# A change to a kernel

A Trainium2 kernel in raw Bass. Each change is traced through the code before it is run; then its result is given, and at the end why.

## The inputs

From the reference program:

~~~python
kernel_name = 'mk_macaron_d1_jaxref_r8_aa1f4d'
~~~

The reference program's inputs, by name, type and shape:

~~~text
L0_attn_x: float32 [4, 512, 256]
L0_attn_W_in: float32 [256, 256]
L0_attn_W_out: float32 [256, 256]
L0_attn_log_A: float32 [32, 8]
L0_attn_W_dt: float32 [32, 256]
L0_attn_b_dt: float32 [32]
L0_ffn_gate_w: float32 [16, 256]
L0_ffn_gate_b: float32 [16]
L0_ffn_w1_shared: float32 [256, 176]
L0_ffn_w2_shared: float32 [176, 256]
L0_ffn_w3_shared: float32 [256, 176]
L0_ffn_w1_routed: float32 [16, 256, 176]
L0_ffn_w2_routed: float32 [16, 176, 256]
L0_ffn_w3_routed: float32 [16, 256, 176]
~~~

## The kernel

This version passes the check below. Parts that the changes do not touch are left out, as marked.

~~~python
import concourse.bass as bass
from concourse import mybir
from contextlib import ExitStack
import numpy as np
B, T, D = 4, 512, 256
H = 176
NE, TOPK = 16, 4
HEADS = 32
P = 128
N = B * T
NT = N // P
DC = D // P
HC = H // 2
HB = H - P
HD = P + 64
NSLOT_MAX = (N * TOPK + NE * (P - 1)) // P
UN = 4
NS = NSLOT_MAX
NT_TE = -(-NS // UN) * UN
STEPS = NT + NS
LAG_X, LAG_H, LAG_T, LAG_Y = 0, 1, 2, 4
PE_UN = 2 * UN
NHD = 4
DVE_UP = (0, 1, 2, 3, 15)
POOL_UP = tuple(e for e in range(NE) if e not in DVE_UP)
SH_ENDS, SH_ALL = 10, NT + 1
CHAIN_HIGHS = {2: (7, 8), 3: (9, 10), 4: (11, 12), 5: (13,), 6: (14,)}
TERMS = TOPK + 1
SCATTER = (1,)
LAG_S = 8
LOADS_AFTER = (1, 4, 7, 10, 13)
EPS = 1e-5
W13 = DC * 2 * H
W2C = 2 * D
WE = W13 + W2C
GS = 2 * H + NE
WSH = DC * GS + W2C
MCH = 256
NMC = N // MCH
MT = MCH // P
M_LAG = 4
MAMBA_E = 12
MW = 3 * DC * D
UP_AGAIN = [sum(e >= MAMBA_E for e in u) for u in (DVE_UP, POOL_UP)]
SET_SIGMOID, SET_SQRT, SET_LN_EXP, SET_SILU = 2, 3, 6, 18
C_ID, C_TOK, C_IE, C_J128, C_ONE, C_GB, C_MB = 0, 128, 144, 160, 176, 177, 193
NCST = C_MB + 4
H_TRI, H_ONE, H_I128, H_INS = 0, 128, 256, 384
NHCST = 384 + NT_TE
def build(nc, x_d, w13r_d, w2r_d, w13s_d, w2s_d, wm_d, cst_d, hcst_d, out_d):
    f32, f32r, f16, i32, u32 = (mybir.dt.float32, mybir.dt.float32r, mybir.dt.float16,
                                mybir.dt.int32, mybir.dt.uint32)
    ALU = mybir.AluOpType
    ACT = mybir.ActivationFunctionType
    AX = mybir.AxisListType
    ds = bass.ds
    ctx = ExitStack()
    with ctx:
        def sb(name, shape, dt=f32):
            return ctx.enter_context(nc.sbuf_tensor(name, shape, dt))
        def sem(name):
            return ctx.enter_context(nc.semaphore(name))
        xn_dram = nc.dram_tensor("xn_scratch", (N, D), f32, kind="Internal").ap()
        sh_dram = nc.dram_tensor("shared_scratch", (N, D), f32, kind="Internal").ap()
        ys_dram = nc.dram_tensor("ys_scratch", (NS * P, D), f32, kind="Internal").ap()
        yt_dram = [nc.dram_tensor(f"token_rows{f}", (N * TOPK, D), f32, kind="Internal").ap() for f in range(2)]
# ... lines 67 to 73 left out
        stage = [sb("stage0", [P, WSH]), sb("stage1", [P, WE])]
# ... lines 75 to 83 left out
        yb4 = yb + [stage[0][:, b * D:(b + 1) * D] for b in range(2)]
# ... lines 85 to 106 left out
        si = sb("si", [P, NT * TOPK], i32)
# ... lines 108 to 117 left out
        rowf = r1(880, 880 + NS)
        rawlg = r1(0, 256)
        gsum = r1(0, 256)
        gexc = r1(256, 512)
# ... lines 122 to 140 left out
        m_r = [ring_f[:, 1024 + b * 512:1024 + (b + 1) * 512] for b in range(2)]
        pb = [ctx.enter_context(nc.psum_tensor(f"bank{i}", [P, 512], f32)) for i in range(8)]
        q_xT, q_xp, q_z, q_y = pb[0:2], pb[2:5], pb[5:7], pb[7]
        p_xT, p_h, p_hT, p_y = pb[0:2], pb[2:4], pb[4:6], pb[6:8]
        p_xA, p_hA = pb[0:2] + pb[6:8], pb[2:6]
        p_hS, p_yS = [pb[7], pb[2], pb[4], pb[5]], [pb[6], pb[3]]
        p_sig, p_exc, p_slot = pb[1][:, 256:512], pb[1][:, 256:512], pb[1][:, 0:256]
        p_if4, p_rw = pb[1][:, 0:64], pb[1][:, 64:80]
        p_cnt, p_ntl, p_ctl = pb[1][:, 128:144], pb[1][:, 144:160], pb[1][:, 160:176]
        p_ctc = pb[1][:, 176:177]
        p_slotf, p_si, p_loi, p_hii = (pb[0][:, k * 64:(k + 1) * 64] for k in range(4))
        p_si, p_loi, p_hii = p_si.bitcast(i32), p_loi.bitcast(i32), p_hii.bitcast(i32)
        p_rank = [pb[1][:, 256 + b * NS:256 + (b + 1) * NS] for b in range(2)]
        p_pre, p_tot, p_tok, p_te = (pb[0][:, 0:NT * NE], pb[0][:, NT * NE:2 * NT * NE], pb[1][:, 0:NS],
                                     pb[1][0:1, 128:128 + NT_TE])
        s_cst = sem("constants_loaded")
        s_hcst = sem("half_constants_loaded")
        s_x = [sem(f"x_loaded{i}") for i in range(4)]
        s_wsh = sem("shared_up_loaded")
        s_wsd = sem("shared_down_loaded")
        s_cs = [sem(f"shared_fetched{b}") for b in range(4)]
        s_sw = [sem(f"shared_written{b}") for b in range(2)]
        s_hs = sem("shared_hidden_turned")
        s_we = [sem(f"experts_loaded{i}") for i in range(MAMBA_E // 2)]
        s_wf = [sem(f"late_expert_loaded{i}") for i in range(NE - MAMBA_E)]
        s_wm = sem("mamba_loaded")
# ... lines 167 to 189 left out
        s_y = sem("y_sums")
        s_yo = sem("y_out")
        s_yw = [sem(f"y_written{b}") for b in range(2)]
        s_sig = sem("sigmoid_ready")
        s_mem = sem("members_ready")
        s_cum = sem("counts_ready")
        s_pk = sem("picks_ready")
        s_pkb = sem("pick_tiles_ready")
        s_pka = sem("pick_slots_ready")
        s_pkd = sem("picks_used")
        s_te = sem("tile_ends_ready")
        s_ted = sem("tile_experts_summed")
        s_rt = sem("tile_experts_ready")
        s_ti = sem("token_indices_ready")
        s_cg = [[sem(f"combine_gathered{b}_{q}") for q in range(TOPK)] for b in range(4)]
        s_cd = sem("combined")
        s_ri = sem("row_indices_ready")
        s_ysc = [sem(f"y_scattered{b}") for b in range(4)]
        s_cr = [sem(f"token_rows_loaded{b}") for b in range(4)]
        s_dv = sem("dve_chain")
        s_fin = sem("layer_done")
        s_out = sem("out_written")
        m_s = {n: sem("m_" + n) for n in ("var", "ln", "r0", "scale", "xn", "xt", "xin", "xp", "xps", "z",
                                          "abs", "relu", "exp", "log", "sp", "a", "scan", "y", "res", "neg")}
        def tiles_of(k, ring):
            return -(-(NS - k) // ring)
        def highs(f, e):
            return e - NHD + 1 if f == 0 else NE - NHD + e - MAMBA_E + 1
        def term(f, t, q):
            pair = f * NT * TERMS + (t // 2) * 2 * TERMS
            return pair + (t % 2 * TERMS + q if tile_by_tile(f, t // 2) else 2 * q + t % 2) + 1
        def tile_by_tile(f, pair):
            return f == 1 or pair == NT // 2 - 1
        def staggered(stages):
            for s in range(NMC + M_LAG):
                for lag, stage_of in stages:
                    if 0 <= s - lag < NMC:
                        stage_of(s - lag)
        block = ctx.enter_context(nc.Block())
        def step(i, c, count, stages):
            for lag, stage in stages:
                if isinstance(i, int) and not 0 <= c - lag < count:
                    continue
                stage(i, c - lag)
        def pipeline(eng, count, stages, un=UN):
            last = max(lag for lag, _ in stages)
            depth = last + 2
            bodies = (count - depth) // un
            for c in range(depth):
                step(0, c, count, stages)
            with eng.Fori(0, bodies) as i:
                for c in range(depth, depth + un):
                    step(i, c, count, stages)
            for c in range(depth + bodies * un, count + last):
                step(0, c, count, stages)
        def picked(t):
            return SH_ENDS + (t + 1) * (SH_ALL - SH_ENDS) // NT
        @block.sync
        def _(sp):
# ... lines 249 to 256 left out
            def load_experts(g):
                e = slice(2 * g, 2 * g + 2)
                sp.dma_start(raw_routed[g][:, :, 1, 0:W13], w13r_d[e].rearrange("e p c -> p e c")).then_inc(s_we[g], 16)
                sp.dma_start(raw_routed[g][:, :, 1, W13:WE], w2r_d[e].rearrange("e p c -> p e c")
                             ).then_inc(s_we[g], 16)
            def load_late(e):
                lo = raw_routed[e // 2][:, e % 2, 1, :]
                sp.dma_start(lo[:, 0:W13], w13r_d[e]).then_inc(s_wf[e - MAMBA_E], 16)
                sp.dma_start(lo[:, W13:WE], w2r_d[e]).then_inc(s_wf[e - MAMBA_E], 16)
            def xn_out(f, t):
                sp.wait_ge(s_xn, f * NT + t + 1)
                sp.dma_start(xn_dram[t * P:(t + 1) * P, :], xg[t % UN]).then_inc(s_xw[t % UN], 16)
            def y_out(f, i, c):
                j = i * UN + c
                sp.wait_ge(s_yo, f * STEPS + NT + j + 1)
                sp.dma_start(ys_dram[ds(j * P, P), :], yb[c % 2]).then_inc(s_yw[c % 2], 16)
            def shared_out(f, t):
                sp.wait_ge(s_yo, f * STEPS + t + 1)
                sp.dma_start(sh_dram[t * P:(t + 1) * P, :], sh_out[t % 2]).then_inc(s_sw[t % 2], 16)
            def shared_in(f, t):
                if t >= 4:
                    sp.wait_ge(s_cd, term(f, t - 4, TERMS - 1))
                sp.dma_start(cg[t % 4][:, TOPK, :], sh_dram[t * P:(t + 1) * P, :]).then_inc(s_cs[t % 4], 16)
            def rows_in(f, t):
                if f in SCATTER:
                    sp.dma_start(cg[t % 4][:, 0:TOPK, :], yt_dram[f][t * P * TOPK:(t + 1) * P * TOPK, :]
                                 .rearrange("(p k) d -> p k d", k=TOPK)).then_inc(s_cr[t % 4], 16)
            for f in range(2):
                if f == 1:
                    sp.wait_ge(m_s["res"], NMC)
                for t in range(NT):
                    xn_out(f, t)
                    if f == 0 and t in LOADS_AFTER:
                        load_experts(LOADS_AFTER.index(t))
                if f == 0:
                    load_experts(len(LOADS_AFTER))
                for e in range(MAMBA_E, NE - 1):
                    load_late(e)
                for t in range(6):
                    shared_out(f, t)
                sp.wait_ge(s_ht, f * STEPS + 8)
                load_late(NE - 1)
                for t in range(6, NT):
                    shared_out(f, t)
                for k in range(UN if f not in SCATTER else 0):
                    y_out(f, 0, k)
                if f == 0:
                    if f in SCATTER:
                        sp.wait_ge(s_yo, NT + NS)
                        for b in range(4):
                            sp.wait_ge(s_ysc[b], 16 * tiles_of(b, 4))
                    sp.wait_ge(s_rt, 1)
                    sp.dma_start(stage[0][:, 0:1024], wm_d[:, 0:1024]).then_inc(s_wm, 16)
                    sp.dma_start(stage[1][:, 0:512], wm_d[:, 1024:MW]).then_inc(s_wm, 16)
                if f not in SCATTER:
                    with sp.Fori(1, NS // UN) as i:
                        for k in range(UN):
                            y_out(f, i, k)
                    for j in range(NS // UN * UN, NS):
                        y_out(f, 0, j)
                for b in range(2):
                    sp.wait_ge(s_sw[b], 16 * (NT // 2) * (f + 1))
                if f in SCATTER:
                    sp.wait_ge(s_yo, (f + 1) * STEPS)
                    for b in range(4):
                        sp.wait_ge(s_ysc[b], 16 * tiles_of(b, 4) * (SCATTER.index(f) + 1))
                for t in range(NT if f == 0 else 4):
                    shared_in(f, t)
                    rows_in(f, t)
            o_v = out_d.rearrange("(t p) d -> p t d", p=P)
            for t in range(NT):
                sp.wait_ge(s_cd, term(1, t, TERMS - 1))
                sp.dma_start(o_v[:, t:t + 1, :], xres[:, t:t + 1, :]).then_inc(s_out, 16)
                if t + 4 < NT:
                    shared_in(1, t + 4)
                    rows_in(1, t + 4)
            sp.wait_ge(s_out, 16 * NT)
        @block.gpsimd
        def _(pool):
            def low(e, rows, cols):
                return pool.tensor_tensor(w_routed[0:rows, e, 1, cols], raw_routed[e // 2][0:rows, e % 2, 1, cols],
                                          w_routed[0:rows, e, 0, cols].bitcast(f32), ALU.subtract)
            def low_expert(f, e):
                if f == 0 and e < NHD:
                    pool.wait_ge(s_whd, e + 1)
                else:
                    pool.wait_ge(s_whi, highs(f, e))
                low(e, P, slice(W13, WE)).then_inc(s_wlo, 1)
                if e in POOL_UP:
                    low(e, P, slice(0, W13)).then_inc(s_wlo, 1)
            def norm(f, t):
                if f == 0 and t in (0, 4):
                    pool.wait_ge(s_nm, t // 4 + 1)
                if f == 1 and t == 0:
                    pool.wait_ge(s_nm, 3)
                if f == 1 or t >= UN:
                    pool.wait_ge(s_xt, f * STEPS + t - UN + 1)
                    pool.wait_ge(s_xw[t % UN], 16 * (f * (NT // UN) + t // UN))
                pool.tensor_scalar(xg[t % UN], xres[:, t, :], rstd[:, t:t + 1], nmr[:, t:t + 1], ALU.mult, ALU.add
                                   ).then_inc(s_xn, 1)
            def gather(f, j):
                if j >= UN:
                    pool.wait_ge(s_xt, f * STEPS + NT + j - UN + 1)
                pool.indirect_dma_start(xg[j % UN], None, xn_dram,
                                        bass.IndirectOffsetOnAxis(ap=tokidx[:, j:j + 1], axis=0)
                                        ).then_inc(s_g[j % UN], 16)
            def scatter(f, j):
                pool.wait_ge(s_yo, f * STEPS + NT + j + 1)
                pool.indirect_dma_start(yt_dram[f], bass.IndirectOffsetOnAxis(ap=rowidx[:, j:j + 1], axis=0),
                                        yb4[j % 4], None, bounds_check=N * TOPK - 1, oob_is_err=False
                                        ).then_inc(s_ysc[j % 4], 16)
            def combine(f, t):
                if t >= 4:
                    pool.wait_ge(s_cd, term(f, t - 4, TERMS - 1))
                for q in range(TOPK):
                    n = t * TOPK + q
                    pool.indirect_dma_start(cg[t % 4][:, q, :], None, ys_dram,
                                            bass.IndirectOffsetOnAxis(ap=si[:, n:n + 1], axis=0)
                                            ).then_inc(s_cg[t % 4][q], 16)
            for f in range(2):
                for t in range(NT):
                    norm(f, t)
                for e in range(0 if f == 0 else MAMBA_E, NE):
                    low_expert(f, e)
                pool.wait_ge(s_ti, f + 1)
                for k in range(UN):
                    pool.wait_ge(s_xw[k], 16 * (NT // UN) * (f + 1))
                if f in SCATTER:
                    for j in range(NS + LAG_S):
                        if j < NS:
                            gather(f, j)
                        if j == LAG_S:
                            pool.wait_ge(s_ri, SCATTER.index(f) + 1)
                        if j >= LAG_S:
                            scatter(f, j - LAG_S)
                    continue
                for j in range(NS):
                    gather(f, j)
                for b in range(2):
                    pool.wait_ge(s_yw[b], 16 * tiles_of(b, 2) * (f + 1))
                for t in range(NT):
                    combine(f, t)
        @block.scalar
        def _(act):
            def table(n):
                act.add_instruction(mybir.InstLoadActFuncSet(
                    name=nc.get_next_instruction_name(), act_func_set_id=n, engine=mybir.EngineType.Activation))
            def high_up(f, e):
                if e < MAMBA_E:
                    act.wait_ge(s_we[e // 2], 32)
                else:
                    act.wait_ge(s_wf[e - MAMBA_E], 32 * (f + 1))
                if e == NE - 1:
                    act.wait_ge(s_ht, f * STEPS + NT - 2)
                act.activation(w_routed[:, e, 0, 0:W13], raw_routed[e // 2][:, e % 2, 1, 0:W13], ACT.Copy)
            def high_down(e):
                act.activation(w_routed[:, e, 0, W13:WE], raw_routed[e // 2][:, e % 2, 1, W13:WE], ACT.Copy
                               ).then_inc(s_whi, 1)
            def high_expert(f, e):
                high_up(f, e)
                high_down(e)
            def deviation(n, tt):
                act.wait_ge(s_ln, n + 1)
                act.activation(rstd[:, tt], rstd[:, tt], ACT.Sqrt).then_inc(s_sd, 1)
            def act_x(base):
                def stage(i, c):
                    n, b = base + i * UN + c, c % 2
                    act.wait_ge(s_xt, n + 1)
                    act.wait_ge(s_h, n - 1)
                    act.activation(xT[b][0], p_xT[b][:, 0:DC * P], ACT.Copy).then_inc(s_xhi, 1)
                return stage
            def act_ht(base):
                def stage(i, c):
                    n, b = base + i * UN + c, c % 2
                    act.wait_ge(s_ht, n + 1)
                    act.wait_ge(s_y, n - 1)
                    act.activation(hT[b][0], p_hT[b][:, 0:2 * P], ACT.Copy).then_inc(s_hhi, 1)
                return stage
            def act_first(base):
                def stage(i, c):
                    n, b = base + i * UN + c, c % 2
                    act.wait_ge(s_h, n + 1)
                    act.wait_ge(s_ht, n - 1)
                    act.activation(up[b], p_h[b][:, H:2 * H], ACT.Copy).then_inc(s_a, 1)
                return stage
            def act_slot_out(f, base):
                def stage(i, c):
                    b = c % 2
                    act.wait_ge(s_y, base + i * UN + c + 1)
                    if f in SCATTER:
                        if not (isinstance(i, int) and c < 4):
                            act.wait_ge(s_ysc[c % 4], 16 * (SCATTER.index(f) * tiles_of(c % 4, 4) + i + c // 4))
                        act.activation(yb4[c % 4], p_y[b][:, 0:D], ACT.Copy).then_inc(s_yo, 1)
                        return
                    if not (isinstance(i, int) and i * UN + c < 2):
                        act.wait_ge(s_yw[b], 16 * (f * tiles_of(b, 2) + i * (UN // 2) + c // 2))
                    act.activation(yb[b], p_y[b][:, 0:D], ACT.Copy).then_inc(s_yo, 1)
                return stage
            def act_silu(base):
                def stage(i, c):
                    act.wait_ge(s_m, base + i * UN + c + 1)
                    act.activation(hid[c % 2][:, 0:HD + HB], hid[c % 2][:, 0:HD + HB], ACT.Silu).then_inc(s_s, 1)
                return stage
            def xs_high(f, t):
                act.wait_ge(s_xt, f * STEPS + t + 1)
                if t >= 4:
                    act.wait_ge(s_h, f * STEPS + t - 3)
                act.activation(xT4[t % 4][0], p_xA[t % 4][:, 0:DC * P], ACT.Copy).then_inc(s_xhi, 1)
            def silu(f, t):
                act.wait_ge(s_h, f * STEPS + t + 1)
                act.activation(hidk[t], p_hA[t % 4][:, 0:H], ACT.Silu).then_inc(s_a, 1)
            def logits(f, t):
                act.wait_ge(s_h, f * STEPS + t + 1)
                act.activation(rawlg[:, t * NE:(t + 1) * NE], p_hA[t % 4][:, 2 * H:GS], ACT.Copy).then_inc(s_lg, 1)
            def copy_hidden(f, n):
                act.wait_ge(s_ht, f * STEPS + n + 1)
                if n >= 3:
                    act.wait_ge(s_y, f * STEPS + n - 2)
                act.activation(hTs[n % 3][0:HC, :], p_hS[n % 4][0:HC, 0:2 * P], ACT.Copy).then_inc(s_hs, 1)
            def evict(f, t):
                act.wait_ge(s_y, f * STEPS + t + 1)
                if t >= 2:
                    act.wait_ge(s_sw[t % 2], 16 * (f * (NT // 2) + t // 2))
                act.activation(sh_out[t % 2], p_yS[t % 2][:, 0:D], ACT.Copy, scale=0.5).then_inc(s_yo, 1)
            def shared_step(f, n):
                if n < NT:
                    copy_hidden(f, n)
                evict(f, n - 2)
            def scale_pick(f, t):
                act.wait_ge(s_pkb, f * NT + t + 1)
                if t >= 3:
                    act.wait_ge(s_pkd, f * NT + t - 2)
                act.activation(pickS[t % 3], pickB[t % 3], ACT.Copy, scale=cst[:, C_TOK + t:C_TOK + t + 1]
                               ).then_inc(s_pk, 1)
            table(SET_SQRT)
            for f in range(2):
# ... lines 493 to 543 left out
                if f == 0:
                    act.wait_ge(s_y, STEPS)
                    table(SET_LN_EXP)
                    act.activation(nega[:, :], cst[:, C_MB:C_MB + DC], ACT.Exp).then_inc(m_s["neg"], 1)
# ... lines 548 to 550 left out
                    def root(c):
                        tt = slice(c * MT, (c + 1) * MT)
                        act.wait_ge(m_s["var"], c + 1)
                        act.activation(rstd[:, tt], veps[:, tt], ACT.Ln).then_inc(m_s["ln"], 1)
                        act.wait_ge(m_s["ln"], c + 1)
                        act.activation(rstd[:, tt], rstd[:, tt], ACT.Exp, scale=-0.5).then_inc(m_s["r0"], 1)
                    def normalise(c):
                        act.wait_ge(m_s["scale"], c + 1)
                        if c >= 2:
                            act.wait_ge(m_s["xt"], c - 1)
                        for q in range(MT):
                            t = c * MT + q
                            last = act.activation(m_xn[c % 2][:, q, :], xres[:, t, :], ACT.Identity,
                                                  bias=nmr[:, t:t + 1], scale=rstd[:, t:t + 1])
                        last.then_inc(m_s["xn"], 1)
                    def x_in(c):
                        act.wait_ge(m_s["xt"], c + 1)
                        if c >= 2:
                            act.wait_ge(m_s["xp"], c - 1)
                        act.activation(m_xT[c % 2], q_xT[c % 2][:, :], ACT.Copy).then_inc(m_s["xin"], 1)
                    def xp_in(c):
                        act.wait_ge(m_s["xp"], c + 1)
                        if c >= 1:
                            act.wait_ge(m_s["z"], c)
                        act.activation(m_xp, q_xp[c % 3][:, :], ACT.Copy).then_inc(m_s["xps"], 1)
# ... lines 576 to 590 left out
                    def decay(c):
                        act.wait_ge(m_s["sp"], c + 1)
                        for q in range(DC):
                            qs = slice(q * MCH, (q + 1) * MCH)
                            last = act.activation(m_t[c % 2][:, qs], m_t[c % 2][:, qs], ACT.Exp,
                                                  scale=nega[:, q:q + 1])
                        last.then_inc(m_s["a"], 1)
# ... lines 598 to 600 left out
        def _(dve):
            chain = [0]
            def link(ins):
                chain[0] += 1
                ins.then_inc(s_dv, 1)
                dve.wait_ge(s_dv, chain[0])
            def mark(ins):
                chain[0] += 1
                ins.then_inc(s_dv, 1)
                return chain[0]
            def statistics(t):
                return dve.bn_stats(stats[:, t, :], xres[:, t, :])
            def variances(first, end):
                for t in range(first, end):
                    last = dve.bn_aggr(mv[:, t, :], stats[:, t, :])
                link(last)
                dve.tensor_scalar(rstd[:, first:end], mv[:, first:end, 1], EPS, None, ALU.add).then_inc(s_ln, 1)
            def scales(n, first, end):
                tt = slice(first, end)
                dve.wait_ge(s_sd, n + 1)
                link(dve.reciprocal(rstd[:, tt], rstd[:, tt]))
                dve.scalar_tensor_tensor(nmr[:, tt], mv[:, tt, 0], -1.0, rstd[:, tt], ALU.mult, ALU.mult
                                         ).then_inc(s_nm, 1)
            def dve_x(base):
                def stage(i, c):
                    b = c % 2
                    dve.wait_ge(s_xhi, base + i * UN + c + 1)
                    dve.tensor_tensor(xT[b][1], p_xT[b][:, 0:DC * P], xT[b][0].bitcast(f32),
                                      ALU.subtract).then_inc(s_xlo, 1)
                return stage
            def dve_ht(f):
                def stage(i, c):
                    b = c % 2
                    dve.wait_ge(s_hhi, f * NS + i * UN + c + 1)
                    dve.tensor_tensor(hT[b][1][:, 0:P], p_hT[b][:, 0:P], hT[b][0][:, 0:P].bitcast(f32), ALU.subtract)
                    rest = hT[b][0][64:P, P:2 * P]
                    dve.tensor_tensor(rest, p_hT[b][64:P, P:2 * P], rest.bitcast(f32), ALU.subtract).then_inc(s_hlo, 1)
                return stage
            def dve_product(base):
                def stage(i, c):
                    b = c % 2
                    dve.wait_ge(s_a, base + i * UN + c + 1)
                    dve.tensor_tensor(hid[b][:, HD:HD + HB], p_h[b][:, P:H], up[b][:, P:H], ALU.mult)
                    dve.tensor_tensor(hid[b][:, 0:H], p_h[b][:, 0:H], up[b], ALU.mult).then_inc(s_m, 1)
                return stage
            def xs_low(f, t):
                dve.wait_ge(s_xhi, f * STEPS + t + 1)
                dve.tensor_tensor(xT4[t % 4][1], p_xA[t % 4][:, 0:DC * P], xT4[t % 4][0].bitcast(f32), ALU.subtract
                                  ).then_inc(s_xlo, 1)
            def product(f, t):
                dve.wait_ge(s_a, f * STEPS + t + 1)
                dve.tensor_tensor(hidk[t], p_hA[t % 4][:, H:2 * H], hidk[t], ALU.mult).then_inc(s_m, 1)
            def high_expert(e):
                dve.wait_ge(s_we[e // 2], 32)
                dve.tensor_copy(w_routed[:, e, 0, 0:W13], raw_routed[e // 2][:, e % 2, 1, 0:W13])
                dve.tensor_copy(w_routed[:, e, 0, W13:WE], raw_routed[e // 2][:, e % 2, 1, W13:WE]
                                ).then_inc(s_whd, 1)
            def low_up(f, e):
                if f == 0 and e < NHD:
                    dve.wait_ge(s_whd, e + 1)
                else:
                    dve.wait_ge(s_whi, highs(f, e))
                up = slice(0, W13)
                dve.tensor_tensor(w_routed[:, e, 1, up], raw_routed[e // 2][:, e % 2, 1, up],
                                  w_routed[:, e, 0, up].bitcast(f32), ALU.subtract).then_inc(s_wla, 1)
# ... lines 666 to 686 left out
            def route_weights(f):
                v4 = v8[:, :, 0:TOPK]
                link(dve.tensor_reduce(wsum, v4, AX.X, ALU.add))
                link(dve.reciprocal(p_rw, wsum))
                dve.scalar_tensor_tensor(wk[:, :].rearrange("p (t k) -> p t k", k=TOPK), v4, 0.5,
                                         p_rw.unsqueeze(2).broadcast_to((P, NT, TOPK)), ALU.mult, ALU.mult)
            def route_slots(f):
# ... lines 694 to 717 left out
                for k in range(UN):
                    dve.wait_ge(s_xw[k], 16 * (NT // UN) * (f + 1))
                link(dve.tensor_tensor(prod, oh, sl.unsqueeze(2).broadcast_to((P, NT, TOPK, NE)), ALU.mult))
                link(dve.tensor_reduce(p_slotf, prod.rearrange("p t k e -> p (t k) e"), AX.X, ALU.add))
                dve.tensor_copy(si[:, :], p_slotf).then_inc(s_te, 1)
                link(dve.tensor_copy(p_si, p_slotf))
                dve.tensor_single_scalar(p_loi, p_si, P - 1, ALU.bitwise_and)
                link(dve.tensor_single_scalar(p_hii, p_si, 7, ALU.logical_shift_right))
            def pick(f, t):
                if t >= 3:
                    dve.wait_ge(s_pkd, f * NT + t - 2)
                q = slice(t * TOPK, (t + 1) * TOPK)
                dve.tensor_tensor(pickB[t % 3], hcst[:, H_INS:H_INS + NS].unsqueeze(1).broadcast_to((P, TOPK, NS)),
                                  p_hii[:, q].unsqueeze(2).broadcast_to((P, TOPK, NS)), ALU.is_equal).then_inc(s_pkb, 1)
                dve.tensor_tensor(pickA[t % 3], hcst[:, H_I128:H_I128 + P].unsqueeze(1).broadcast_to((P, TOPK, P)),
                                  p_loi[:, q].unsqueeze(2).broadcast_to((P, TOPK, P)), ALU.is_equal).then_inc(s_pka, 1)
            def route_end(f):
                dve.wait_ge(s_ted, f + 1)
                dve.wait_ge(s_pkd, (f + 1) * NT)
                dve.tensor_scalar(tokidx[:, :], p_tok, -1.0, 0.0, ALU.add, ALU.max).then_inc(s_ti, 1)
                dve.tensor_scalar(te[:, :], p_te, float(NE - 1), None, ALU.min).then_inc(s_rt, 1)
                if f in SCATTER:
                    link(dve.tensor_scalar(rowf, p_rank[0], -float(TOPK), None, ALU.add))
                    link(dve.scalar_tensor_tensor(rowf, p_rank[1], 2.0, rowf, ALU.mult, ALU.add))
                    dve.scalar_tensor_tensor(rowidx[:, :], p_tok, 4.0, rowf, ALU.mult, ALU.add).then_inc(s_ri, 1)
                for b in range(2):
                    dve.memset(hid[b][:, H:HD], 0.0)
                    dve.memset(hid[b][:, HD + HB:2 * P], 0.0)
            def combine(f, i, c):
                def add(q, b):
                    t = i * 4 + 2 * c + b
                    xr = xres[:, ds(t, 1), :].rearrange("p o d -> p (o d)")
                    buf = cg[2 * c + b]
                    if q:
                        pair = f * NT * TERMS + (i * 2 + c) * 2 * TERMS
                        dve.wait_ge(s_cd, pair + (b * TERMS + q if by_tile else 2 * (q - 1) + b + 1))
                    if q == 0:
                        dve.wait_ge(s_cs[2 * c + b], 16 * (f * (NT // 4) + i + 1))
                        dve.tensor_tensor(xr, xr, buf[:, TOPK, :], ALU.add).then_inc(s_cd, 1)
                    else:
                        if f not in SCATTER:
                            dve.wait_ge(s_cg[2 * c + b][q - 1], 16 * (f * (NT // 4) + i + 1))
                        elif q == 1:
                            dve.wait_ge(s_cr[2 * c + b], 16 * (SCATTER.index(f) * (NT // 4) + i + 1))
                        dve.scalar_tensor_tensor(xr, buf[:, q - 1, :], wk[:, ds(t * TOPK + q - 1, 1)], xr,
                                                 ALU.mult, ALU.add).then_inc(s_cd, 1)
                by_tile = f == 1 or tile_by_tile(f, i * 2 + c)
                if by_tile:
                    for b in range(2):
                        for q in range(TERMS):
                            add(q, b)
                else:
                    for b in range(2 if f not in SCATTER else 0):
                        dve.wait_ge(s_cg[2 * c + b][TOPK - 1], 16 * (f * (NT // 4) + i + 1))
                    for q in range(TERMS):
                        for b in range(2):
                            add(q, b)
            def quarter(q):
                dve.wait_ge(s_x[q], 16)
                for t in range(4 * q, 4 * q + 4):
                    last = statistics(t)
                return last
            def shared_up():
                dve.wait_ge(s_shi, 1)
                up = slice(0, DC * GS)
                dve.tensor_tensor(w_shared[:, 1, up], raw_shared[:, 1, up], w_shared[:, 0, up].bitcast(f32),
                                  ALU.subtract).then_inc(s_slo, 1)
            for f in range(2):
                base = f * STEPS
                if f == 0:
                    link(quarter(0))
# ... lines 789 to 825 left out
                else:
                    newton = [0]
                    def combined(c):
                        combine(0, c // 2, c % 2)
                        dve.wait_ge(s_cd, term(0, c * MT + 1, TERMS - 1))
                        for t in range(c * MT, (c + 1) * MT):
                            last = statistics(t)
                        link(last)
                        for t in range(c * MT, (c + 1) * MT):
                            last = dve.bn_aggr(mv[:, t, :], stats[:, t, :])
                        link(last)
                        tt = slice(c * MT, (c + 1) * MT)
                        dve.tensor_scalar(veps[:, tt], mv[:, tt, 1], EPS, None, ALU.add).then_inc(m_s["var"], 1)
                    def newton_step(n):
                        def stage_of(c):
# ... lines 841 to 858 left out
                    def softplus(c):
                        dve.wait_ge(m_s["log"], c + 1)
                        dve.tensor_tensor(m_t[c % 2], m_t[c % 2], m_r[c % 2], ALU.add).then_inc(m_s["sp"], 1)
                    def scan(c):
                        dve.wait_ge(m_s["a"], c + 1)
                        if c >= 2:
                            dve.wait_ge(m_s["y"], c - 1)
                        if c % (T // MCH):
                            dve.wait_ge(m_s["scan"], c)
                        for q in range(DC):
                            qs = slice(q * MCH, (q + 1) * MCH)
                            first = m_y[(c - 1) % 2][:, (q + 1) * MCH - 1:(q + 1) * MCH]
                            last = dve.tensor_tensor_scan(m_y[c % 2][:, qs], m_t[c % 2][:, qs], q_xp[c % 3][:, qs],
                                                          first if c % (T // MCH) else 0.0, ALU.mult, ALU.add)
                        last.then_inc(m_s["scan"], 1)
                    def residual(c):
                        dve.wait_ge(m_s["y"], c + 1)
                        xr = xres[:, c * MT:(c + 1) * MT, :]
                        dve.tensor_tensor(xr, xr, q_y[:, :].rearrange("p (t d) -> p t d", t=MT), ALU.add
                                          ).then_inc(m_s["res"], 1)
                    def next_statistics(c):
                        dve.wait_ge(m_s["res"], c + 1)
                        for t in range(c * MT, (c + 1) * MT):
                            last = statistics(t)
                        if c == NMC - 1:
                            link(last)
# ... lines 885 to 890 left out
        def _(pe):
            def mm3(out, pairs):
                terms = [(a, b) for (a0, a1, b0, b1) in pairs for a, b in ((a0, b0), (a1, b0), (a0, b1))]
                for q, (a, b) in enumerate(terms):
                    last = pe.matmul(out, a, b, start=(q == 0), stop=(q == len(terms) - 1))
                return last
            e_reg = [[pe.alloc_register(f"expert{g}_{k}") for k in range(UN)] for g in range(2)]
            def pe_experts(i, c):
                if c % UN == 0:
                    pe.reg_load(e_reg[c // UN % 2], te[0:1, ds(i * PE_UN + c, UN)])
            def routed_weights(c):
                e = pe.snap(e_reg[c // UN % 2][c % UN], min_val=0, max_val=NE - 1)
                return lambda rows, h, a, m: w_routed[0:rows, ds(e, 1), h, a:a + m]
            def pe_x(f, base):
                def stage(i, c):
                    b, k = c % 2, c % UN
                    pe.wait_ge(s_g[k], 16 * (f * tiles_of(k, UN) + i * (PE_UN // UN) + c // UN + 1))
                    if isinstance(i, int) and c < 2:
                        pe.wait_ge(s_xlo, base + c - 1)
                    for q in range(DC):
                        last = pe.transpose(p_xT[b][:, q * P:(q + 1) * P], xg[k][:, q * P:(q + 1) * P], ident)
                    last.then_inc(s_xt, 1)
                return stage
            def pe_hidden(base):
                def stage(i, c):
                    n, b = base + i * PE_UN + c, c % 2
                    w = routed_weights(c)
                    pe.wait_ge(s_xlo, n + 1)
                    if isinstance(i, int) and c < 2:
                        pe.wait_ge(s_m, n - 1)
                    mm3(p_h[b][:, 0:2 * H], [(xT[b][0][:, q * P:(q + 1) * P], xT[b][1][:, q * P:(q + 1) * P],
                                              w(P, 0, q * 2 * H, 2 * H), w(P, 1, q * 2 * H, 2 * H)) for q in range(DC)]
                        ).then_inc(s_h, 1)
                return stage
            def pe_out(f, base):
                def stage(i, c):
                    n, b = base + i * PE_UN + c, c % 2
                    w = routed_weights(c)
                    pe.wait_ge(s_hlo, f * NS + i * PE_UN + c + 1)
                    pe.wait_ge(s_yo, n - 1)
                    hi, lo = hT[b]
                    for q, (a, v) in enumerate([(hi[:, 0:P], w(P, 0, W13, D)),
# ... lines 933 to 939 left out
            def pe_ht(f, base):
                def stage(i, c):
                    n, b = base + i * PE_UN + c, c % 2
                    pe.wait_ge(s_s, f * NS + i * PE_UN + c + 1)
                    if f == 1 and isinstance(i, int) and c < 2:
                        pe.wait_ge(s_hlo, NS + c - 1)
                    pe.transpose(p_hT[b][:, 0:P], hid[b][:, 0:P], ident)
                    pe.transpose(p_hT[b][:, P:2 * P], hid[b][:, P:2 * P], ident
                                 ).then_inc(s_ht, 1)
                return stage
            def turn_x(f, t):
                pe.wait_ge(s_xn, f * NT + t + 1)
                if t >= 4:
                    pe.wait_ge(s_xlo, f * STEPS + t - 3)
                for q in range(DC):
                    last = pe.transpose(p_xA[t % 4][:, q * P:(q + 1) * P], xg[t % UN][:, q * P:(q + 1) * P], ident)
                last.then_inc(s_xt, 1)
            def hidden(f, t):
                pe.wait_ge(s_xlo, f * STEPS + t + 1)
                if t >= 4:
                    pe.wait_ge(s_m, f * STEPS + t - 3)
                    pe.wait_ge(s_lg, f * NT + t - 3)
                b = t % 4
                mm3(p_hA[b][:, 0:GS], [(xT4[b][0][:, q * P:(q + 1) * P], xT4[b][1][:, q * P:(q + 1) * P],
                                        w_shared[:, 0, q * GS:(q + 1) * GS], w_shared[:, 1, q * GS:(q + 1) * GS])
                                       for q in range(DC)]).then_inc(s_h, 1)
            def turn_hidden(f, n):
                if n == 0:
                    pe.wait_ge(s_xlo, f * STEPS + NT)
                if n < 4:
                    pe.wait_ge(s_m, f * STEPS + (1, 13, 15, 16)[n])
                else:
                    pe.wait_ge(s_hs, f * NT + n - 3)
                for q in range(2):
                    last = pe.transpose(p_hS[n % 4][0:HC, q * P:(q + 1) * P], hidk[n][:, q * HC:(q + 1) * HC], ident)
                last.then_inc(s_ht, 1)
            def shared_out(f, t):
                pe.wait_ge(s_hs, f * NT + t + 1)
                if t == 1:
                    pe.wait_ge(s_m, f * STEPS + NT - 2)
                if t >= 2:
                    pe.wait_ge(s_yo, f * STEPS + t - 1)
                if f == 0 and t == 0:
                    pe.wait_ge(s_wsd, 16)
                for q in range(2):
                    last = pe.matmul(p_yS[t % 2][:, 0:D], hTs[t % 3][0:HC, q * P:(q + 1) * P],
                                     w2_shared[:, q * D:(q + 1) * D], start=(q == 0), stop=(q == 1))
                last.then_inc(s_y, 1)
            def shared_step(f, n):
                if n < NT:
                    turn_hidden(f, n)
                shared_out(f, n - 1)
            def count(f):
                pe.wait_ge(s_mem, f + 1)
                for k in range(TOPK):
                    pe.matmul(p_pre, hcst[:, H_TRI:H_TRI + P], oh[:, :, k, :], start=(k == 0), stop=(k == TOPK - 1))
                for k in range(TOPK):
                    last = pe.matmul(p_tot.rearrange("p (e t) -> p t e", e=NE), hcst[:, H_ONE:H_ONE + P], oh[:, :, k, :],
                                     start=(k == 0), stop=(k == TOPK - 1))
                last.then_inc(s_cum, 1)
            def tile_experts(f):
                pe.wait_ge(s_te, f + 1)
                pe.matmul(p_te, hcst[0:NE, H_ONE:H_ONE + 1], teq[0:NE, :], start=True, stop=True).then_inc(s_ted, 1)
            def pick(f, t):
                pe.wait_ge(s_pka, f * NT + t + 1)
                pe.wait_ge(s_pk, f * NT + t + 1)
                for k in range(TOPK):
                    last = pe.matmul(p_tok, pickA[t % 3][:, k, :], pickS[t % 3][:, k, :],
                                     start=(t == 0 and k == 0), stop=(t == NT - 1 and k == TOPK - 1 and f not in SCATTER))
                if f in SCATTER:
                    for k, bit in ((1, 0), (2, 1), (3, 0), (3, 1)):
                        last = pe.matmul(p_rank[bit], pickA[t % 3][:, k, :], pickB[t % 3][:, k, :],
                                         start=False, stop=(t == NT - 1 and k == 3 and bit == 1))
                last.then_inc(s_pkd, 1)
            pe.wait_ge(s_cst, 16)
            for f in range(2):
# ... lines 1016 to 1032 left out
                for t in range(NT):
                    pick(f, t)
                    for n in range(picked(t - 1), picked(t)):
                        shared_step(f, n)
                pe.wait_ge(s_yo, base + NT)
                pe.wait_ge(s_rt, f + 1)
                pe.wait_ge(s_wla, len(DVE_UP) + f * UP_AGAIN[0])
# ... lines 1040 to 1045 left out
                    def turn(c):
                        pe.wait_ge(m_s["xn"], c + 1)
                        if c >= 2:
                            pe.wait_ge(m_s["xin"], c - 1)
                        for q in range(DC):
                            for u in range(MT):
                                last = pe.transpose(q_xT[c % 2][:, q * MCH + u * P:q * MCH + (u + 1) * P],
                                                    m_xn[c % 2][:, u, q * P:(q + 1) * P], ident)
                        last.then_inc(m_s["xt"], 1)
                    def by_channel(out, m, src):
                        for e in range(DC):
                            for q in range(DC):
                                last = pe.matmul(out[:, e * MCH:(e + 1) * MCH],
                                                 m_w[m][:, q * D + e * P:q * D + (e + 1) * P],
                                                 src[:, q * MCH:(q + 1) * MCH], start=(q == 0), stop=(q == DC - 1))
                        return last
                    def inputs(c):
                        pe.wait_ge(m_s["xin"], c + 1)
                        if c >= 3:
                            pe.wait_ge(m_s["scan"], c - 2)
                        by_channel(q_xp[c % 3], 0, m_xT[c % 2]).then_inc(m_s["xp"], 1)
                    def step_sizes(c):
                        pe.wait_ge(m_s["xps"], c + 1)
                        if c >= 2:
                            pe.wait_ge(m_s["abs"], c - 1)
                        by_channel(q_z[c % 2], 1, m_xp).then_inc(m_s["z"], 1)
                    def outputs(c):
                        pe.wait_ge(m_s["scan"], c + 1)
                        if c >= 1:
                            pe.wait_ge(m_s["res"], c)
                        for u in range(MT):
                            for q in range(DC):
                                last = pe.matmul(q_y[:, u * D:(u + 1) * D],
                                                 m_y[c % 2][:, q * MCH + u * P:q * MCH + (u + 1) * P],
                                                 m_w[2][:, q * D:(q + 1) * D], start=(q == 0), stop=(q == DC - 1))
                        last.then_inc(m_s["y"], 1)
# ... lines 1082 to 1095 left out
def kernel(**inputs):
# ... lines 1097 to 1121 left out
    args = [nc.dram_tensor(k, v.shape, mybir.dt.from_np(v.dtype), kind="ExternalInput").ap()
            for k, v in arrays.items()]
    out = nc.dram_tensor("out", (N, D), mybir.dt.float32, kind="ExternalOutput").ap()
# ... lines 1125 to 1128 left out
~~~

## The check

Each version is built for the chip and then run in the instruction-level simulator with its race detector on. The run must end, and the outputs must be finite and agree with the reference within bounds. A version can fail by a data race, a semaphore race, a deadlock, NaN or inf, wrong values, a read of memory that it has not written, or a refusal by the build. The simulator fills memory that was never written with NaN and refuses most reads of bytes that still belong to an earlier tile.

## Change 1, to the kernel above

~~~diff
--- before.py
+++ after.py
@@ -26,8 +26,9 @@
 SH_ENDS, SH_ALL = 10, NT + 1
 CHAIN_HIGHS = {2: (7, 8), 3: (9, 10), 4: (11, 12), 5: (13,), 6: (14,)}
 TERMS = TOPK + 1
-SCATTER = (1,)
+SCATTER = (0,1)
 LAG_S = 8
+NO_ROW = 1 << 16
 LOADS_AFTER = (1, 4, 7, 10, 13)
 EPS = 1e-5
 W13 = DC * 2 * H
@@ -150,6 +151,7 @@
         p_ctc = pb[1][:, 176:177]
         p_slotf, p_si, p_loi, p_hii = (pb[0][:, k * 64:(k + 1) * 64] for k in range(4))
         p_si, p_loi, p_hii = p_si.bitcast(i32), p_loi.bitcast(i32), p_hii.bitcast(i32)
+        p_odd = gexc[:, 0:64].bitcast(i32)
         p_rank = [pb[1][:, 256 + b * NS:256 + (b + 1) * NS] for b in range(2)]
         p_pre, p_tot, p_tok, p_te = (pb[0][:, 0:NT * NE], pb[0][:, NT * NE:2 * NT * NE], pb[1][:, 0:NS],
                                      pb[1][0:1, 128:128 + NT_TE])
@@ -204,7 +206,8 @@
         s_cg = [[sem(f"combine_gathered{b}_{q}") for q in range(TOPK)] for b in range(4)]
         s_cd = sem("combined")
         s_ri = sem("row_indices_ready")
-        s_ysc = [sem(f"y_scattered{b}") for b in range(4)]
+        s_ysc = {b: sem(f"y_scattered{b}") for b in (0, 2)}
+        s_yh = {b: sem(f"y_in_slots{b}") for b in (1, 3)}
         s_cr = [sem(f"token_rows_loaded{b}") for b in range(4)]
         s_dv = sem("dve_chain")
         s_fin = sem("layer_done")
@@ -277,6 +280,16 @@
                 if t >= 4:
                     sp.wait_ge(s_cd, term(f, t - 4, TERMS - 1))
                 sp.dma_start(cg[t % 4][:, TOPK, :], sh_dram[t * P:(t + 1) * P, :]).then_inc(s_cs[t % 4], 16)
+            def slot_out(f, i, c):
+                j = i * UN + c
+                sp.wait_ge(s_yo, f * STEPS + NT + j + 1)
+                sp.dma_start(ys_dram[ds(j * P, P), :], yb4[c % 4]).then_inc(s_yh[c % 4], 16)
+            def slots_out(f):
+                with sp.Fori(0, NS // UN) as i:
+                    for k in (1, 3):
+                        slot_out(f, i, k)
+                for j in range(NS // UN * UN + 1, NS, 2):
+                    slot_out(f, 0, j)
             def rows_in(f, t):
                 if f in SCATTER:
                     sp.dma_start(cg[t % 4][:, 0:TOPK, :], yt_dram[f][t * P * TOPK:(t + 1) * P * TOPK, :]
@@ -302,9 +315,7 @@
                     y_out(f, 0, k)
                 if f == 0:
                     if f in SCATTER:
-                        sp.wait_ge(s_yo, NT + NS)
-                        for b in range(4):
-                            sp.wait_ge(s_ysc[b], 16 * tiles_of(b, 4))
+                        slots_out(f)
                     sp.wait_ge(s_rt, 1)
                     sp.dma_start(stage[0][:, 0:1024], wm_d[:, 0:1024]).then_inc(s_wm, 16)
                     sp.dma_start(stage[1][:, 0:512], wm_d[:, 1024:MW]).then_inc(s_wm, 16)
@@ -317,8 +328,9 @@
                 for b in range(2):
                     sp.wait_ge(s_sw[b], 16 * (NT // 2) * (f + 1))
                 if f in SCATTER:
-                    sp.wait_ge(s_yo, (f + 1) * STEPS)
-                    for b in range(4):
+                    if f == 1:
+                        slots_out(f)
+                    for b in (0, 2):
                         sp.wait_ge(s_ysc[b], 16 * tiles_of(b, 4) * (SCATTER.index(f) + 1))
                 for t in range(NT if f == 0 else 4):
                     shared_in(f, t)
@@ -371,7 +383,8 @@
                 for q in range(TOPK):
                     n = t * TOPK + q
                     pool.indirect_dma_start(cg[t % 4][:, q, :], None, ys_dram,
-                                            bass.IndirectOffsetOnAxis(ap=si[:, n:n + 1], axis=0)
+                                            bass.IndirectOffsetOnAxis(ap=si[:, n:n + 1], axis=0),
+                                            bounds_check=NS * P - 1, oob_is_err=False
                                             ).then_inc(s_cg[t % 4][q], 16)
             for f in range(2):
                 for t in range(NT):
@@ -387,8 +400,13 @@
                             gather(f, j)
                         if j == LAG_S:
                             pool.wait_ge(s_ri, SCATTER.index(f) + 1)
-                        if j >= LAG_S:
+                        if j >= LAG_S and j % 2 == LAG_S % 2:
                             scatter(f, j - LAG_S)
+                    for b in (1, 3):
+                        pool.wait_ge(s_yh[b], 16 * tiles_of(b, 4) * (SCATTER.index(f) + 1))
+                    for t in range(NT):
+                        pool.wait_ge(s_cr[t % 4], 16 * (SCATTER.index(f) * (NT // 4) + t // 4 + 1))
+                        combine(f, t)
                     continue
                 for j in range(NS):
                     gather(f, j)
@@ -445,7 +463,7 @@
                     act.wait_ge(s_y, base + i * UN + c + 1)
                     if f in SCATTER:
                         if not (isinstance(i, int) and c < 4):
-                            act.wait_ge(s_ysc[c % 4], 16 * (SCATTER.index(f) * tiles_of(c % 4, 4) + i + c // 4))
+                            act.wait_ge((s_yh if c % 2 else s_ysc)[c % 4], 16 * (SCATTER.index(f) * tiles_of(c % 4, 4) + i + c // 4))
                         act.activation(yb4[c % 4], p_y[b][:, 0:D], ACT.Copy).then_inc(s_yo, 1)
                         return
                     if not (isinstance(i, int) and i * UN + c < 2):
@@ -732,6 +750,10 @@
                 dve.tensor_tensor(pickA[t % 3], hcst[:, H_I128:H_I128 + P].unsqueeze(1).broadcast_to((P, TOPK, P)),
                                   p_loi[:, q].unsqueeze(2).broadcast_to((P, TOPK, P)), ALU.is_equal).then_inc(s_pka, 1)
             def route_end(f):
+                if f in SCATTER:
+                    link(dve.tensor_single_scalar(p_odd, p_hii, 1, ALU.bitwise_and))
+                    link(dve.tensor_scalar(rowf[:, 0:64], p_odd, -float(NO_ROW), float(NO_ROW), ALU.mult, ALU.add))
+                    link(dve.tensor_tensor(si[:, :], p_slotf, rowf[:, 0:64], ALU.add))
                 dve.wait_ge(s_ted, f + 1)
                 dve.wait_ge(s_pkd, (f + 1) * NT)
                 dve.tensor_scalar(tokidx[:, :], p_tok, -1.0, 0.0, ALU.add, ALU.max).then_inc(s_ti, 1)
@@ -755,10 +777,7 @@
                         dve.wait_ge(s_cs[2 * c + b], 16 * (f * (NT // 4) + i + 1))
                         dve.tensor_tensor(xr, xr, buf[:, TOPK, :], ALU.add).then_inc(s_cd, 1)
                     else:
-                        if f not in SCATTER:
-                            dve.wait_ge(s_cg[2 * c + b][q - 1], 16 * (f * (NT // 4) + i + 1))
-                        elif q == 1:
-                            dve.wait_ge(s_cr[2 * c + b], 16 * (SCATTER.index(f) * (NT // 4) + i + 1))
+                        dve.wait_ge(s_cg[2 * c + b][q - 1], 16 * (f * (NT // 4) + i + 1))
                         dve.scalar_tensor_tensor(xr, buf[:, q - 1, :], wk[:, ds(t * TOPK + q - 1, 1)], xr,
                                                  ALU.mult, ALU.add).then_inc(s_cd, 1)
                 by_tile = f == 1 or tile_by_tile(f, i * 2 + c)
@@ -767,7 +786,7 @@
                         for q in range(TERMS):
                             add(q, b)
                 else:
-                    for b in range(2 if f not in SCATTER else 0):
+                    for b in range(2):
                         dve.wait_ge(s_cg[2 * c + b][TOPK - 1], 16 * (f * (NT // 4) + i + 1))
                     for q in range(TERMS):
                         for b in range(2):
~~~

### Trace

1. Hunks in order.
 - `SCATTER = (0,1)`, `NO_ROW = 65536`: the scatter path is now taken for f=0 as well; `SCATTER.index(1)` moves from 0 to 1.
 - `p_odd`: an i32 view of `gexc[:, 0:64]` in SBUF.
 - `s_ysc` kept for classes 0 and 2; `s_yh` new for classes 1 and 3.
 - `slot_out`, `slots_out`: SP stores odd tiles from `yb4[1]`, `yb4[3]` to `ys_dram`.
 - SP f=0: `wait_ge(s_yo, NT + NS)` and four `s_ysc` waits replaced by `slots_out(f)`, ahead of the `wm_d` loads into `stage[0][:, 0:1024]` and `stage[1][:, 0:512]`.
 - SP before `shared_in`: `s_yo` wait dropped, `slots_out` for f=1, waits on `s_ysc[0]`, `s_ysc[2]`.
 - Pool `combine`: bounds check NS*P-1.
 - Pool: scatter of even tiles only, then waits on `s_yh`, `s_cr`, then `combine`.
 - ACT `act_slot_out`: picks `s_yh` or `s_ysc` by class.
 - DVE `route_end`: three linked instructions altering `si`.
 - DVE `combine`: waits on `s_cg` always.

2. Sizes. N = 2048, NT = 16, NS = (8192 + 2032)//128 = 79, STEPS = 95. `tiles_of(k, 4)` is 20, 20, 20, 19 for classes 0 to 3. Tile 78 is class 2, tile 77 class 1, tile 75 the last of class 3.

3. `slots_out(0)`: Fori has 79//4 = 19 trips; trip 0 stores tiles 1 and 3, trip 9 stores 37 and 39, trip 18 stores 73 and 75. The tail `range(77, 79, 2)` stores 77. Class 1 receives 20 stores, class 3 receives 19, which matches `tiles_of`. For tile 77 the wait is `s_yo >= 16 + 78 = 94`.

4. Act's ring waits. Tile 5 (class 1, i=0) waits `s_yh[1] >= 16`, given by the store of tile 1; tile 4 waits `s_ysc[0] >= 16`, given by scatter 0. In f=1 tile 3 waits 16*19 on `s_yh[3]`, all of f=0's stores. A cycle? SP's store of tile 1 needs only `s_yo >= 18`; Pool's scatter 0 comes at j=8 after `s_ri`, and gathers up to j=8 need `s_xt` only through tile 4, which PE can provide. No cycle appears.

5. Pool parity. `j % 2 == LAG_S % 2` with LAG_S = 8 gives j = 8, 10, ..., 86, so scatters 0, 2, ..., 78: 40 scatters, 20 in each class. This agrees with the count that SP waits for.

6. `si` values. `rowf` = 65536 - 65536*odd, so an even-tile slot becomes at least 65536, beyond NS*P-1 = 10111, and its gather is dropped; an odd-tile slot is kept. Largest value 75647 is exact in fp32. `p_hii` is the only PSUM input of its instruction, and `p_slotf` of its own. Each write is followed by `link`, so same-engine reads are covered, as the Trainium skill's VectorE page demands with its remark that the DRAIN does not make a read-after-write safe. Pool reads `si` after `s_ti`, which DVE raises later than the linked write.

7. Do `rowf` and `p_odd` now clobber anything live, since they are written ahead of `dve.wait_ge(s_pkd, (f + 1) * NT)`? The layout behind `r1`, `pickA`, `pickB` and `pickS` is left out, so this stays open and carries no weight.

8. `rows_in` then `combine`. `rows_in` fills all four columns of `cg[t % 4]` from `yt_dram`, odd-tile rows included, where nothing was ever scattered. Pool waits `s_cr[t % 4]` at 16*(4f + t//4 + 1), then the gathers overwrite exactly the odd-tile rows. Even-tile rows keep scattered data. Every row that DVE multiplies is thus replaced or valid, since `combine(f,...)` waits `s_cg`; the copies of never-written scratch remain a lesser doubt. Buffer reuse is held by `s_cd` in both `shared_in` and Pool `combine`.

9. The `wm_d` load. What does the removed block take away? Before, SP waited `s_yo >= 16 + 79 = 95` and every scatter's completion. The destination is `stage[0][:, 0:1024]`. The ring is `yb4 = yb + [stage[0][:, b * D:(b + 1) * D] for b in range(2)]`, with `yb4[c % 4]` covering four classes, so `yb4[2]` is `stage[0][:, 0:256]` and `yb4[3]` is `stage[0][:, 256:512]`. Both lie inside the load's destination.

10. What orders that load after the last users of those buffers? After `slots_out(0)` SP has passed `s_yo >= 94`, meaning ACT has copied tiles through 77. The next line, `sp.wait_ge(s_rt, 1)`, was met when routing ended, before the routed pass. Then the load is issued.
 - Tile 78: ACT executes `act.activation(yb4[c % 4], p_y[b][:, 0:D], ACT.Copy)` into `stage[0][:, 0:256]`, raising `s_yo` to 95. SP did not wait for 95, so the ACT write and the DMA write are unordered.
 - Scatter 78: Pool waits `s_yo >= 95`, then its DMA reads `yb4[2]`, with completion on `s_ysc[2]` = 320. SP tests `s_ysc[2]` only further down, after issuing the load. Scattered rows could carry mamba weights.
 - Store of tile 75 reads `yb4[3]`; its completion is `s_yh[3]` = 304, which SP never waits for before the load. The Trainium skill's DMA page says two DMAs through one engine are not ordered, so SP's issue order does not protect this read.

11. Could another chain order them? ACT's ring wait protects an older occupant from ACT's next copy, not from SP. Tile 77's copy implies `s_yh[1]` and earlier ACT copies, but tile 78 follows it on ACT and no earlier event implies scatter 78. The later `for b in (0, 2): sp.wait_ge(s_ysc[b], ...)` stands after the `wm_d` DMA. The order is open on every schedule.

12. Remaining places. SP before `shared_in` waits `s_ysc` of even classes, covering `rows_in`; Pool covers odd stores with `s_yh` before gathering. Semaphore counts are monotonic with one buffer use in flight per class, so no mixed increments appear there.

13. Weighing. Step 10 is a fault in printed lines, certain to be unordered, and met at the end of the first routed pass, before the combine and outputs. Wrong values or NaN could follow from it, and the unseen layouts of step 7 rank below. The forecast is a data race on `stage[0][:, 0:512]` between the `wm_d` load and the last slot-ring accesses.

Verdict before the run: it fails with a data race (chance of passing: 6 in 100).

### Result

The version failed with a data race.

~~~text
RaceCondition: Single-core race (core 0)
WRITE(stage0) without proper synchronization with prior op READ(stage0) that updates y_scattered2 to 304, but this WRITE only waited on y_scattered2 >= 288. Both are SDMA packets (numbered per (queue, engine) ring, over the whole run, in the order their producers registered them): prior is packets on SWDGE queue 0 (qPoolDynamic) engines 0,1,2,3,4,5,6,7,8,9,10,11,12,13,14,15 (#116 on engine 0); current is packets on HWDGE queue of SP (qSPDynamicHW) engines 0,1,2,3,4,5,6,7,8,9,10,11,12,13,14,15 (#99 on engine 0): different DMA queues, and nothing but a waited semaphore orders packets across queu [cut]
Prior Instruction I-987 :  PL DMACopy out=[dt.float32@token_rows0_set:[[256, 8192], [1, 256]]] in=[dt.float32@stage0_set:[[1248, 128], [1, 256]], dt.int32@rowidx_set+74:[[79, 128], [1, 1]], R[Pool_val_8191_985]] queue=qPoolDynamic mode=Copy oob_is_err=False cce_op=AluOpType.bypass single_packet=False ant_dge_precooked=False  update:S[y_scattered2]+=16
Current Instruction I-191 :  SP DMACopy wait:S[tile_experts_ready]>=1 out=[dt.float32@stage0_set:[[1248, 128], [1, 1024]]] in=[dt.float32@in_wm_set:[[1536, 128], [1, 1024]]] queue=qSPDynamicHW mode=Copy oob_is_err=True cce_op=AluOpType.bypass single_packet=False ant_dge_precooked=True  update:S[mamba_loaded]+=16
~~~

## Why change 1 failed

Another version passed the same check. Against the failing version:

~~~diff
--- before.py
+++ after.py
@@ -26,7 +26,7 @@
 SH_ENDS, SH_ALL = 10, NT + 1
 CHAIN_HIGHS = {2: (7, 8), 3: (9, 10), 4: (11, 12), 5: (13,), 6: (14,)}
 TERMS = TOPK + 1
-SCATTER = (0,1)
+SCATTER = (1,)
 LAG_S = 8
 NO_ROW = 1 << 16
 LOADS_AFTER = (1, 4, 7, 10, 13)
@@ -206,6 +206,7 @@
         s_cg = [[sem(f"combine_gathered{b}_{q}") for q in range(TOPK)] for b in range(4)]
         s_cd = sem("combined")
         s_ri = sem("row_indices_ready")
+        s_fill = sem("token_rows_filled")
         s_ysc = {b: sem(f"y_scattered{b}") for b in (0, 2)}
         s_yh = {b: sem(f"y_in_slots{b}") for b in (1, 3)}
         s_cr = [sem(f"token_rows_loaded{b}") for b in range(4)]
@@ -290,6 +291,10 @@
                         slot_out(f, i, k)
                 for j in range(NS // UN * UN + 1, NS, 2):
                     slot_out(f, 0, j)
+            def fill(t):
+                rows = N * TOPK // NT
+                r = t % TOPK * rows
+                sp.dma_start(yt_dram[1][t * rows:(t + 1) * rows, :], x_d[r:r + rows, :]).then_inc(s_fill, 16)
             def rows_in(f, t):
                 if f in SCATTER:
                     sp.dma_start(cg[t % 4][:, 0:TOPK, :], yt_dram[f][t * P * TOPK:(t + 1) * P * TOPK, :]
@@ -335,6 +340,8 @@
                 for t in range(NT if f == 0 else 4):
                     shared_in(f, t)
                     rows_in(f, t)
+                    if f == 0:
+                        fill(t)
             o_v = out_d.rearrange("(t p) d -> p t d", p=P)
             for t in range(NT):
                 sp.wait_ge(s_cd, term(1, t, TERMS - 1))
@@ -400,6 +407,7 @@
                             gather(f, j)
                         if j == LAG_S:
                             pool.wait_ge(s_ri, SCATTER.index(f) + 1)
+                            pool.wait_ge(s_fill, 16 * NT)
                         if j >= LAG_S and j % 2 == LAG_S % 2:
                             scatter(f, j - LAG_S)
                     for b in (1, 3):
~~~

In round 0 the slot ring `yb4` and the Mamba weights share bytes: `yb4[2]` is `stage[0][:, 0:256]`, and SP loads `wm_d` into `stage[0][:, 0:1024]`. The change deleted `sp.wait_ge(s_yo, NT + NS)` and the four `s_ysc` waits ahead of that load. `slots_out(0)` stores only odd tiles; its last wait, for tile 77, is `s_yo >= 94`.

By then ACT has copied tile 74, whose ring wait was `s_ysc[2] >= 16 * 18 = 288`. That is the 288 credited to SP. Scatter 74, named by `rowidx_set+74`, is the 19th of class 2 and brings the semaphore to 304. Ahead of the load only tile 78's copy waits for 304, and SP does not wait for that copy before it issues the load. So I-191 may overwrite the rows that I-987 still reads.

The rule is in the message: different DMA queues are ordered only by a waited semaphore. The DMA page agrees that a completion semaphore is the ordering available.

`SCATTER = (1,)` removes the pair: round 0 no longer uses the stage ring, and the `wm_d` load is issued only in round 0. That cures it by giving up the round-0 scatter. In the passing kernel the same setting protected it. A chip could be harmed too: weights could be scattered as token rows, or tile 78's copy could overwrite weights (not run).

The trace in hindsight. The forecast was right. Step 10 decided it, from the deleted waits and the overlap in `stage[0]`; it named tile 78's copy and scatter and tile 75's store, while the checker met scatter 74 first, by the same cause.

Step 9 is false of the kernel before the change: "Before, SP waited `s_yo >= 16 + 79 = 95`". With `SCATTER = (1,)` the test `if f in SCATTER` under `if f == 0` never held, so those waits were never issued. Step 10's use of the DMA page for tile 75's store goes too far: within one queue of one SDMA engine, the page says, an earlier descriptor has finished reading when a later one completes, so that read was not shown to be exposed. Step 11's "not from SP" is false: ACT's ring wait reached SP through `s_yo`, as 288.

Step 8's doubt was sound: odd-tile rows of `yt_dram` had no writer. The passing version closes it for round 1 with `fill`; its failure was not run. Step 7 rested on left-out layout; the later pass settles it only for round 1 in the simulator.

To carry over. When a change replaces waits for a whole buffer ring with stores of only some slots, list the last reader and writer of each remaining slot, and check that a semaphore wait covers them before the next DMA overwrites those bytes.
